# Gathered embeddings, pairwise kernel products and a three-layer scoring network

A Trainium2 kernel in raw Bass, and a series of changes to it. Each change is traced through the code, then its result is given.

The batch of 512 rows is taken as four tiles of 128, two per trip of a two-trip loop that every engine runs. GpSimd gathers 32 embedding fields per tile; the tensor engine transposes them in groups of four into `emb_ps`, and ACT copies them to `emb_t`. For some fields of the later groups, ACT and DVE instead write a rounded part and a remainder to one partition half of `emb_parts`, and SP copies that half to the other by DMA. The tensor engine multiplies by the kernel in 48 units through three `t_ps` buffers, DVE multiplies each unit by the other embeddings into eight `product` buffers, and DVE and ACT sum these into `pij`, for eight units after partial sums by GpSimd. The dense layers run as five tail stages between the units of the following tile, with the last tile's done after the tensor engine's loop; counting semaphores, eight of them started at `SEED` = 96, order everything.

## The inputs

The reference program's inputs, by name, type and shape:

~~~text
dense_ctx: float32 [512, 16]
ids: int32 [512, 32]
tbl_0: float32 [12500, 64]
tbl_1: float32 [12500, 64]
tbl_2: float32 [12500, 64]
tbl_3: float32 [125000, 64]
tbl_4: float32 [1000, 64]
tbl_5: float32 [12500, 64]
tbl_6: float32 [1250, 64]
tbl_7: float32 [1000, 64]
tbl_8: float32 [1250, 64]
tbl_9: float32 [1250, 64]
tbl_10: float32 [12500, 64]
tbl_11: float32 [1000, 64]
tbl_12: float32 [1250, 64]
tbl_13: float32 [125000, 64]
tbl_14: float32 [125000, 64]
tbl_15: float32 [1000, 64]
tbl_16: float32 [1000, 64]
tbl_17: float32 [12500, 64]
tbl_18: float32 [12500, 64]
tbl_19: float32 [1000, 64]
tbl_20: float32 [12500, 64]
tbl_21: float32 [1000, 64]
tbl_22: float32 [1250, 64]
tbl_23: float32 [1000, 64]
tbl_24: float32 [1250, 64]
tbl_25: float32 [1250, 64]
tbl_26: float32 [1250, 64]
tbl_27: float32 [1000, 64]
tbl_28: float32 [1000, 64]
tbl_29: float32 [1250, 64]
tbl_30: float32 [1000, 64]
tbl_31: float32 [1000, 64]
W_top1: float32 [272, 512]
b_top1: float32 [512]
W_top2: float32 [512, 256]
b_top2: float32 [256]
W_top3: float32 [256, 1]
L0_rec_kernel: float32 [64, 496, 64]
L0_rec_W: float32 [256, 496]
L0_rec_b: float32 [256]
~~~

## The kernel

This version passes the check below.

~~~python
from contextlib import ExitStack
import concourse.bass as bass
from concourse import mybir
FIELDS, DIM = 32, 64
PAIRS = FIELDS * (FIELDS - 1) // 2
PAIR_SPLIT = 4
PBLOCK = PAIRS // PAIR_SPLIT
BATCH, ROWS = 512, 128
TILES = BATCH // ROWS
STEPS = TILES // 2
D1, CTX, H1, H2 = 256, 16, 512, 256
GROUP = 4
GROUPS = FIELDS // GROUP
MIXED_FROM = 4
SPLIT_FIELDS = [j for j in range(FIELDS) if j // GROUP >= MIXED_FROM and j % GROUP >= GROUP // 2]
WHOLE_FIELDS = [j for j in range(1, FIELDS) if j not in SPLIT_FIELDS]
MIXED_GROUPS = GROUPS - MIXED_FROM
ACT_SHARE = 0.48
POOL_UNITS = (21, 24, 27, 30, 33, 36, 39, 42)
EARLY_GATHERS = 16
POOL_LEVELS = (32, 16, 8)
POOL_LAG = 5
KCHUNK = 16 * DIM
RAW_BUFFERS = 3
def first_column(j):
    return sum(k for k in WHOLE_FIELDS if k < j and k % 2 == j % 2) * DIM
def first_split_column(j):
    return sum(k for k in SPLIT_FIELDS if k < j) * DIM
KCOLS = max(first_column(j) + j * DIM for j in WHOLE_FIELDS)
KCHUNKS = -(-KCOLS // KCHUNK)
SPLIT_COLS = first_split_column(FIELDS)
def cut_units():
    order = []
    for group in range(GROUPS):
        kinds = [], []
        for j in range(max(1, group * GROUP), (group + 1) * GROUP):
            parts = 1 if j <= 16 else 2 if j < FIELDS - 2 else 3
            edges = [j * c // parts for c in range(parts + 1)]
            kinds[j in SPLIT_FIELDS].extend((j, a, b - a) for a, b in zip(edges, edges[1:]))
        for c in range(max(map(len, kinds))):
            order += [kind[c] for kind in kinds if c < len(kind)]
    return order
UNITS_OF = cut_units()
UNITS = len(UNITS_OF)
SEED = 2 * UNITS
T_BUFFERS = 3
PRODUCT_BUFFERS = 8
assert UNITS % T_BUFFERS == 0 and UNITS % PRODUCT_BUFFERS == 0
TAIL_STAGES = 5
TAIL_PARTS = {14: (0, 0, 4), 19: (1, 0, 1), 20: (1, 1, 2), 24: (2, 0, 1), 25: (2, 1, 2), 27: (2, 2, 3),
              28: (2, 3, 4), 34: (3, 0, 1), 35: (3, 1, 2), 40: (4, 0, 1)}
TAIL_BLOCKS = (PAIR_SPLIT, D1 // 128, H1 // 128, H2 // 128, 1)
LAST_PIJ_AT = 46
LAST_PIJ_BLOCKS = PAIR_SPLIT - 1
def act_pairs(u):
    if u in POOL_UNITS:
        return 0
    pairs = [0 if v in POOL_UNITS else UNITS_OF[v][2] for v in range(u + 1)]
    share = round(sum(pairs) * ACT_SHARE) - round(sum(pairs[:u]) * ACT_SHARE)
    return min(max(1, share), max(1, UNITS_OF[u][2] - 1))
def sums_behind(u):
    own = [u - 1] if u > 1 and u - 1 not in POOL_UNITS else []
    pooled = [u - POOL_LAG] if u - POOL_LAG in POOL_UNITS else []
    return own + pooled + ([u] if u == UNITS - 1 else [])
DVE_ORDER = [v for u in range(UNITS) for v in sums_behind(u)]
ACT_ORDER = [u for u in range(UNITS) if u not in POOL_UNITS]
assert sorted(DVE_ORDER) == list(range(1, UNITS)) and POOL_LAG < PRODUCT_BUFFERS
def summed(order, u):
    if u < 0:
        return summed(order, u + UNITS) - len(order)
    while u >= 0 and u not in order:
        u -= 1
    return order.index(u) + 1 if u >= 0 else 0
ROWS_AT = {2: 3, 6: 4, 14: 5, 21: 6, 29: 7, 37: 0, 41: 1, 45: 2}
FIRST_ROWS_AT = {0: 1, 3: 2, 7: 3, 9: 4, 14: 5, 21: 6, 29: 7, 37: 0, 41: 1, 45: 2}
NEXT_TILE_FROM = 37
ROWS_LAG = 2
ROW_SLOTS = 4
def in_last_pij(v):
    j, i0, _ = UNITS_OF[v]
    return j * (j - 1) // 2 + i0 < LAST_PIJ_BLOCKS * PBLOCK
def begins_group(u):
    group = UNITS_OF[u][0] // GROUP
    return group if u == 0 or UNITS_OF[u - 1][0] // GROUP != group else None
def rows_at(eng, step, h, u, do, lag=0):
    group, first = ROWS_AT.get(u - lag), FIRST_ROWS_AT.get(u - lag)
    if h == 0 and group != first:
        if first is not None:
            with eng.If(step < 1):
                do(step, h, first)
        if group is not None:
            with eng.If(step > 0):
                do(step, h, group)
    elif group is not None and u - lag < NEXT_TILE_FROM:
        do(step, h, group)
    elif group is not None and h == 0:
        do(step, 1, group)
    elif group is not None:
        with eng.If(step < STEPS - 1):
            do(step + 1, 0, group)
def units_through(group):
    if group < 0:
        return units_through(group + GROUPS) - UNITS
    return sum(j // GROUP <= group for j, *_ in UNITS_OF)
SPLIT_AHEAD = 3
SPLIT_LAG = 1
SPLIT_AT = {3 * c: j for c, j in enumerate(SPLIT_FIELDS[SPLIT_AHEAD:])}
def build(nc, tables, ids, k_cols, k_twice, w_pairs, b_pairs, ctx_t, w1, b1, w2, b2, w3, y):
    f32, f32r, i32 = mybir.dt.float32, mybir.dt.float32r, mybir.dt.int32
    ALU, ACT, AX = mybir.AluOpType, mybir.ActivationFunctionType, mybir.AxisListType
    ctx = ExitStack()
    with ctx:
        def sb(name, shape, dt=f32):
            return ctx.enter_context(nc.sbuf_tensor(name, shape, dt))
        def sem(name):
            return ctx.enter_context(nc.semaphore(name))
        k_sb = sb("k_sb", [128, KCOLS])
        ids_sb = sb("ids_sb", [ROWS, TILES + 1, FIELDS], i32)
        rows_id = [sb(f"rows_id{h}", [ROWS, FIELDS], i32) for h in range(2)]
        emb = [sb(f"emb{h}", [ROWS, FIELDS * DIM]) for h in range(2)]
        emb_t = [[sb(f"emb_t{s}{p}", [128, GROUP // 2 * ROWS]) for p in range(2)] for s in range(ROW_SLOTS)]
        emb_parts = [[sb(f"emb_parts{s}{p}", [128, 2, ROWS], f32r) for p in range(2)] for s in range(2)]
        k_raw = [sb(f"k_raw{r}", [128, (FIELDS - 1) * DIM]) for r in range(RAW_BUFFERS)]
        k_split = sb("k_split", [128, SPLIT_COLS], f32r)
        product = [sb(f"product{g}", [ROWS, 16, DIM]) for g in range(PRODUCT_BUFFERS)]
        pij = [sb(f"pij{h}", [ROWS, PAIRS]) for h in range(2)]
        pij_t = sb("pij_t", [PBLOCK, PAIR_SPLIT, ROWS])
        z_t = sb("z_t", [128, D1 // 128, ROWS])
        h1_t = sb("h1_t", [128, H1 // 128, ROWS])
        h2_t = sb("h2_t", [128, H2 // 128, ROWS])
        y_row = sb("y_row", [1, ROWS + BATCH])
        ident = sb("ident", [128, 128])
        w_pairs_sb = sb("w_pairs_sb", [PBLOCK, PAIR_SPLIT, D1])
        b_pairs_sb = sb("b_pairs_sb", [128, D1 // 128])
        ctx_sb = sb("ctx_sb", [CTX, ROWS + BATCH])
        w1z_sb = sb("w1z_sb", [128, D1 // 128, H1])
        w1c_sb = sb("w1c_sb", [CTX, H1])
        b1_sb = sb("b1_sb", [128, H1 // 128])
        w2_sb = sb("w2_sb", [128, H1 // 128, H2])
        b2_sb = sb("b2_sb", [128, H2 // 128])
        w3_sb = sb("w3_sb", [128, H2 // 128])
        t_ps = [ctx.enter_context(nc.psum_tensor(f"t_ps{p}", [ROWS, 16, DIM], f32))
                for p in range(T_BUFFERS)]
        emb_ps = ctx.enter_context(nc.psum_tensor("emb_ps", [128, 512], f32))
        tail_ps = ctx.enter_context(nc.psum_tensor("tail_ps", [128, 512], f32))
        ids_loaded = sem("ids_loaded")
        ids_copied = sem("ids_copied")
        gathered = [[sem(f"gathered{h}_{g}") for g in range(GROUPS)] for h in range(2)]
        k_loaded = [sem(f"k_loaded{c}") for c in range(KCHUNKS)]
        raw_loaded = [sem(f"raw_loaded{r}") for r in range(RAW_BUFFERS)]
        k_hi_ready = sem("k_hi_ready")
        k_split_ready = sem("k_split_ready")
        pool_added = sem("pool_added")
        weights_loaded = sem("weights_loaded")
        zeroed = sem("zeroed")
        ident_ready = sem("ident_ready")
        emb_in_psum = sem("emb_in_psum")
        emb_copied = sem("emb_copied")
        emb_split = sem("emb_split")
        rows_doubled = [sem(f"rows_doubled{s}") for s in range(2)]
        t_ready = sem("t_ready")
        product_ready = sem("product_ready")
        act_summed = sem("act_summed")
        dve_summed = sem("dve_summed")
        tail_mm = sem("tail_mm")
        tail_out = sem("tail_out")
        last_mm = sem("last_mm")
        last_act = sem("last_act")
        last_dve = sem("last_dve")
        y_stored = sem("y_stored")
        gathers_begun = sem("gathers_begun")
        WEIGHTS = [(w_pairs_sb[:, :, :], w_pairs), (b_pairs_sb[:, :], b_pairs),
                   (w1z_sb[:, :, :], w1[0:D1, :].rearrange("(c p) o -> p c o", p=128)),
                   (ctx_sb[:, :], ctx_t), (w1c_sb[:, :], w1[D1:D1 + CTX, :]), (b1_sb[:, :], b1),
                   (w2_sb[:, :, :], w2.rearrange("(c p) o -> p c o", p=128)),
                   (b2_sb[:, :], b2), (w3_sb[:, :], w3)]
        banks = [emb_ps[:, 0:ROWS]]
        banks += [t_ps[c // 2][:, c % 2 * 8:c % 2 * 8 + ROWS // DIM, :].rearrange("p a e -> p (a e)") for c in range(6)]
        banks += [tail_ps[:, 0:ROWS]]
        z_ps, h1_ps, h2_ps = banks[0:2], banks[2:6], banks[6:8]
        assert len(z_ps) == D1 // 128 and len(h1_ps) == H1 // 128 and len(h2_ps) == H2 // 128
        block = ctx.enter_context(nc.Block())
        @block.sync
        def _(sp):
            sp.dma_start(ids_sb[:, 0:TILES, :], ids.rearrange("(t b) f -> b t f", b=ROWS)).then_inc(ids_loaded, 16)
            for c in range(KCHUNKS):
                if c >= 1:
                    sp.wait_ge(gathered[0][min(c - 1, GROUPS - 2)], 16 * GROUP)
                cols = slice(c * KCHUNK, min((c + 1) * KCHUNK, KCOLS))
                sp.dma_start(k_sb[:, cols], k_cols[:, cols]).then_inc(k_loaded[c], 16)
            with sp.Fori(0, STEPS) as step:
                for h in range(2):
                    for c in range(MIXED_GROUPS):
                        slot = (MIXED_FROM + c) % 2
                        sp.wait_ge(emb_split, SEED + (step * 2 + h) * MIXED_GROUPS + c + 1)
                        for p in range(2):
                            own, other = slice(p * DIM, (p + 1) * DIM), slice((1 - p) * DIM, (2 - p) * DIM)
                            parts = emb_parts[slot][p]
                            sp.dma_start(parts[other, :, :].bitcast(f32), parts[own, :, :].bitcast(f32))\
                              .then_inc(rows_doubled[slot], 16)
                        if h == 0 and c == 0:
                            with sp.If(step < 1):
                                for to, of in WEIGHTS:
                                    sp.dma_start(to, of).then_inc(weights_loaded, 16)
            sp.wait_ge(last_act, 7)
            sp.dma_start(y, y_row[:, ROWS:ROWS + BATCH]).then_inc(y_stored, 16)
            sp.wait_ge(y_stored, 16)
        @block.gpsimd
        def _(pool):
            pool.memset(ident[:, :], 0.0).then_inc(ident_ready, 1)
            pool.wait_ge(ident_ready, 1)
            pool.affine_select(out=ident[:, :], in_=ident[:, :], compare_op=ALU.not_equal, fill=1.0,
                               base=0, pattern=[[-1, 128]], channel_multiplier=1).then_inc(ident_ready, 1)
            pool.wait_ge(ids_loaded, 16)
            def begin_gathers(step, h):
                pool.wait_ge(product_ready, SEED + (step * 2 + h - 1) * UNITS)
                pool.tensor_copy(rows_id[h][:, :], ids_sb[:, bass.ds(step * 2 + h, 1), :]
                                 if not isinstance(step, int) else ids_sb[:, step * 2 + h, :])\
                    .then_inc(ids_copied, 1)
                pool.wait_ge(ids_copied, step * 2 + h + 1)
                pool.sem_inc(gathers_begun, 1)
            def gather(h, fields):
                for f in fields:
                    pool.indirect_dma_start(
                        emb[h][:, f * DIM:(f + 1) * DIM], None, tables[f],
                        bass.IndirectOffsetOnAxis(rows_id[h][:, f:f + 1], 0),
                    ).then_inc(gathered[h][f // GROUP], 16)
            def add_products(step, h, u):
                tile, n = step * 2 + h, UNITS_OF[u][2]
                pool.wait_ge(product_ready, SEED + tile * UNITS + u + 1)
                for c, left in enumerate(POOL_LEVELS):
                    begun = (tile * len(POOL_UNITS) + POOL_UNITS.index(u)) * len(POOL_LEVELS) + c
                    terms = product[u % PRODUCT_BUFFERS]
                    if c > 0:
                        pool.wait_ge(pool_added, begun)
                    pool.tensor_tensor(terms[:, 0:n, 0:left], terms[:, 0:n, 0:left],
                                       terms[:, 0:n, left:2 * left], ALU.add).then_inc(pool_added, 1)
            def gather_next(step, h, fields):
                if h == 0:
                    gather(1, fields)
                else:
                    with pool.If(step < STEPS - 1):
                        gather(0, fields)
            begin_gathers(0, 0)
            gather(0, range(FIELDS))
            with pool.Fori(0, STEPS) as step:
                for h in range(2):
                    if h == 0:
                        begin_gathers(step, 1)
                    else:
                        with pool.If(step < STEPS - 1):
                            begin_gathers(step + 1, 0)
                    gather_next(step, h, range(EARLY_GATHERS))
                    each = (FIELDS - EARLY_GATHERS) // len(POOL_UNITS)
                    for c, u in enumerate(POOL_UNITS):
                        add_products(step, h, u)
                        gather_next(step, h, range(EARLY_GATHERS + c * each, EARLY_GATHERS + (c + 1) * each))
        @block.tensor
        def _(pe):
            pe.wait_ge(ident_ready, 2)
            pe.wait_ge(zeroed, 2 * ROW_SLOTS + 1)
            def transpose_rows(step, h, group):
                pe.wait_ge(emb_copied, SEED + (step * 2 + h) * GROUPS + group)
                splits = max(0, group - MIXED_FROM)
                pe.wait_ge(emb_split, SEED + (step * 2 + h) * MIXED_GROUPS + splits)
                pe.wait_ge(gathered[h][group], (step + 1) * 16 * GROUP)
                for m in range(GROUP // 2):
                    at = (group * GROUP + 2 * m) * DIM
                    done = pe.transpose(emb_ps[:, m * ROWS:(m + 1) * ROWS], emb[h][:, at:at + 2 * DIM], ident[:, :])
                done.then_inc(emb_in_psum, 1)
            def tail(tile, before, stage, first, end):
                if first == 0:
                    pe.wait_ge(tail_out, SEED + tile * TAIL_STAGES + stage)
                if stage == 0:
                    pe.wait_ge(dve_summed, SEED + tile * len(DVE_ORDER))
                    pe.wait_ge(act_summed, SEED + tile * len(ACT_ORDER))
                    for c in range(first, end):
                        done = pe.transpose(tail_ps[0:PBLOCK, c * ROWS:(c + 1) * ROWS],
                                            pij[before][:, c * PBLOCK:(c + 1) * PBLOCK], ident[:, :])
                if stage == 1:
                    pe.wait_ge(weights_loaded, 16 * len(WEIGHTS))
                    for o in range(first, end):
                        for c in range(PAIR_SPLIT):
                            done = pe.matmul(tail_ps[:, o * ROWS:(o + 1) * ROWS],
                                             w_pairs_sb[:, c, o * 128:(o + 1) * 128], pij_t[:, c, :],
                                             start=c == 0, stop=c == PAIR_SPLIT - 1)
                if stage == 2:
                    for o in range(first, end):
                        for c in range(D1 // 128):
                            pe.matmul(tail_ps[:, o * ROWS:(o + 1) * ROWS],
                                      w1z_sb[:, c, o * 128:(o + 1) * 128], z_t[:, c, :],
                                      start=c == 0, stop=False)
                        done = pe.matmul(tail_ps[:, o * ROWS:(o + 1) * ROWS],
                                         w1c_sb[:, o * 128:(o + 1) * 128],
                                         ctx_sb[:, bass.ds(tile * ROWS, ROWS)],
                                         start=False, stop=True)
                if stage == 3:
                    for o in range(first, end):
                        for c in range(H1 // 128):
                            done = pe.matmul(tail_ps[:, o * ROWS:(o + 1) * ROWS],
                                             w2_sb[:, c, o * 128:(o + 1) * 128], h1_t[:, c, :],
                                             start=c == 0, stop=c == H1 // 128 - 1)
                if stage == 4:
                    for c in range(H2 // 128):
                        done = pe.matmul(tail_ps[0:1, 0:ROWS], w3_sb[:, c:c + 1], h2_t[:, c, :],
                                         start=c == 0, stop=c == H2 // 128 - 1)
                if end == TAIL_BLOCKS[stage]:
                    done.then_inc(tail_mm, 1)
            transpose_rows(0, 0, 0)
            with pe.Fori(0, STEPS) as step:
                for h in range(2):
                    for u, (j, i0, n) in enumerate(UNITS_OF):
                        rows_at(pe, step, h, u, transpose_rows)
                        group = begins_group(u)
                        if group is not None:
                            pe.wait_ge(emb_copied, SEED + (step * 2 + h) * GROUPS + group + 1)
                            if group >= MIXED_FROM:
                                before = (group - MIXED_FROM) // 2
                                pe.wait_ge(rows_doubled[group % 2],
                                           ((step * 2 + h) * MIXED_GROUPS // 2 + before + 1) * 32)
                        pe.wait_ge(product_ready, SEED + (step * 2 + h) * UNITS + u + 1 - T_BUFFERS)
                        banks = [(a, min(8, n - a)) for a in range(0, n, 8)]
                        place = j % GROUP // 2
                        if j in WHOLE_FIELDS:
                            at = first_column(j) + i0 * DIM
                            for c in range(at // KCHUNK, (at + n * DIM - 1) // KCHUNK + 1):
                                pe.wait_ge(k_loaded[c], 16)
                            for a, w in banks:
                                done = pe.matmul(t_ps[u % T_BUFFERS][:, a:a + w, :],
                                                 emb_t[j // GROUP % ROW_SLOTS][j % 2][:, place * ROWS:(place + 1) * ROWS],
                                                 k_sb[:, at + a * DIM:at + (a + w) * DIM],
                                                 start=True, stop=True)
                        else:
                            at = first_split_column(j) + i0 * DIM
                            pe.wait_ge(k_split_ready, SPLIT_FIELDS.index(j) + 1)
                            for part in range(2):
                                for a, w in banks:
                                    done = pe.matmul(t_ps[u % T_BUFFERS][:, a:a + w, :],
                                                     emb_parts[j // GROUP % 2][j % 2][:, part, :],
                                                     k_split[:, at + a * DIM:at + (a + w) * DIM],
                                                     start=part == 0, stop=part == 1)
                        done.then_inc(t_ready, 1)
                        if u in TAIL_PARTS:
                            tail(step * 2 + h, 1 - h, *TAIL_PARTS[u])
            pe.wait_ge(tail_out, SEED + TILES * TAIL_STAGES)
            early = [max(c for c, v in enumerate(order) if in_last_pij(v)) + 1 for order in (DVE_ORDER, ACT_ORDER)]
            pe.wait_ge(dve_summed, SEED + (TILES - 1) * len(DVE_ORDER) + early[0])
            pe.wait_ge(act_summed, SEED + (TILES - 1) * len(ACT_ORDER) + early[1])
            def transpose_pij(c):
                return pe.transpose(tail_ps[0:PBLOCK, c * ROWS:(c + 1) * ROWS],
                                    pij[1][:, c * PBLOCK:(c + 1) * PBLOCK], ident[:, :])
            def add_z(c):
                for o in range(D1 // 128):
                    done = pe.matmul(z_ps[o], w_pairs_sb[:, c, o * 128:(o + 1) * 128],
                                     pij_t[:, c, :], start=c == 0, stop=c == PAIR_SPLIT - 1)
                return done
            for c in range(LAST_PIJ_BLOCKS):
                done = transpose_pij(c)
            done.then_inc(last_mm, 1)
            pe.wait_ge(last_act, 1)
            pe.wait_ge(product_ready, SEED + TILES * UNITS - T_BUFFERS + 1)
            for c in range(LAST_PIJ_BLOCKS):
                add_z(c)
            pe.wait_ge(dve_summed, SEED + TILES * len(DVE_ORDER))
            pe.wait_ge(act_summed, SEED + TILES * len(ACT_ORDER))
            transpose_pij(LAST_PIJ_BLOCKS).then_inc(last_mm, 1)
            pe.wait_ge(last_act, 2)
            add_z(LAST_PIJ_BLOCKS).then_inc(last_mm, 1)
            pe.wait_ge(product_ready, SEED + TILES * UNITS)
            for o in range(H1 // 128):
                pe.matmul(h1_ps[o], w1c_sb[:, o * 128:(o + 1) * 128], ctx_sb[:, TILES * ROWS:(TILES + 1) * ROWS],
                          start=True, stop=False)
            pe.wait_ge(last_act, 3)
            pe.wait_ge(last_dve, 1)
            for o in range(H1 // 128):
                for c in range(D1 // 128):
                    done = pe.matmul(h1_ps[o], w1z_sb[:, c, o * 128:(o + 1) * 128], z_t[:, c, :],
                                     start=False, stop=c == D1 // 128 - 1)
                done.then_inc(last_mm, 1)
            for c in range(H1 // 128):
                if c % 2 == 0:
                    pe.wait_ge(last_act, 4 + c // 2)
                else:
                    pe.wait_ge(last_dve, 2 + c // 2)
                for o in range(H2 // 128):
                    done = pe.matmul(h2_ps[o], w2_sb[:, c, o * 128:(o + 1) * 128], h1_t[:, c, :],
                                     start=c == 0, stop=c == H1 // 128 - 1)
            done.then_inc(last_mm, 1)
            for c in range(H2 // 128):
                if c % 2 == 0:
                    pe.wait_ge(last_act, 6)
                else:
                    pe.wait_ge(last_dve, 4)
                done = pe.matmul(emb_ps[0:1, 0:ROWS], w3_sb[:, c:c + 1], h2_t[:, c, :],
                                 start=c == 0, stop=c == H2 // 128 - 1)
            done.then_inc(last_mm, 1)
        @block.vector
        def _(dve):
            for s in range(ROW_SLOTS):
                for p in range(2):
                    dve.memset(emb_t[s][p][(1 - p) * DIM:(2 - p) * DIM, :], 0.0).then_inc(zeroed, 1)
            dve.memset(pij[1][:, :], 0.0).then_inc(zeroed, 1)
            def sum_products(step, h, u):
                j, i0, n = UNITS_OF[u]
                tile, n = step * 2 + h, n - act_pairs(u)
                terms = product[u % PRODUCT_BUFFERS][:, 0:n, :]
                if u in POOL_UNITS:
                    done = (tile * len(POOL_UNITS) + POOL_UNITS.index(u) + 1) * len(POOL_LEVELS)
                    dve.wait_ge(pool_added, done)
                    terms = product[u % PRODUCT_BUFFERS][:, 0:n, 0:POOL_LEVELS[-1]]
                dve.wait_ge(product_ready, SEED + tile * UNITS + u + 1)
                q = j * (j - 1) // 2 + i0
                dve.tensor_reduce(pij[h][:, q:q + n], terms, AX.X, ALU.add).then_inc(dve_summed, 1)
            def split_kernel(j):
                c, at = SPLIT_FIELDS.index(j), first_split_column(j)
                dve.wait_ge(k_hi_ready, c + 1)
                low = k_split[DIM:2 * DIM, at:at + j * DIM]
                dve.tensor_tensor(low, k_raw[c % RAW_BUFFERS][DIM:2 * DIM, 0:j * DIM],
                                  low.bitcast(f32), ALU.subtract).then_inc(k_split_ready, 1)
            def split_rows(step, h, group):
                if group < MIXED_FROM:
                    return
                dve.wait_ge(emb_copied, SEED + (step * 2 + h) * GROUPS + group + 1)
                for p in range(2):
                    parts, own = emb_parts[group % 2][p], slice(p * DIM, (p + 1) * DIM)
                    done = dve.tensor_tensor(parts[own, 1, :], emb_ps[own, ROWS:2 * ROWS],
                                             parts[own, 0, :].bitcast(f32), ALU.subtract)
                done.then_inc(emb_split, 1)
            for j in SPLIT_FIELDS[:SPLIT_AHEAD]:
                split_kernel(j)
            with dve.Fori(0, STEPS) as step:
                for h in range(2):
                    dve.wait_ge(tail_mm, SEED + (step * 2 + h - 1) * TAIL_STAGES + 1)
                    for u, (j, i0, n) in enumerate(UNITS_OF):
                        tile, before = step * 2 + h, u - PRODUCT_BUFFERS
                        dve.wait_ge(t_ready, SEED + tile * UNITS + u + 1)
                        dve.wait_ge(act_summed, SEED + tile * len(ACT_ORDER) + summed(ACT_ORDER, before))
                        dve.wait_ge(dve_summed, SEED + tile * len(DVE_ORDER) + summed(DVE_ORDER, before))
                        dve.tensor_tensor(
                            product[u % PRODUCT_BUFFERS][:, 0:n, :], t_ps[u % T_BUFFERS][:, 0:n, :],
                            emb[h][:, i0 * DIM:(i0 + n) * DIM].rearrange("p (i e) -> p i e", e=DIM),
                            ALU.mult).then_inc(product_ready, 1)
                        if ROWS_AT.get(u - ROWS_LAG, 0) >= MIXED_FROM or FIRST_ROWS_AT.get(u - ROWS_LAG, 0) >= MIXED_FROM:
                            rows_at(dve, step, h, u, split_rows, ROWS_LAG)
                        for v in sums_behind(u):
                            sum_products(step, h, v)
                        if h == 0 and u - SPLIT_LAG in SPLIT_AT:
                            with dve.If(step < 1):
                                split_kernel(SPLIT_AT[u - SPLIT_LAG])
            dve.wait_ge(last_mm, 3)
            dve.wait_ge(weights_loaded, 16 * len(WEIGHTS))
            dve.tensor_scalar(z_t[:, 1, :], z_ps[1], b_pairs_sb[:, 1:2], None, ALU.add)\
               .then_inc(last_dve, 1)
            for c in range(1, H1 // 128, 2):
                dve.wait_ge(last_mm, 4 + c)
                dve.tensor_scalar(h1_t[:, c, :], h1_ps[c], b1_sb[:, c:c + 1], 0.0, ALU.add, ALU.max)\
                   .then_inc(last_dve, 1)
            dve.wait_ge(last_mm, 8)
            dve.tensor_scalar(h2_t[:, 1, :], h2_ps[1], b2_sb[:, 1:2], 0.0, ALU.add, ALU.max)\
               .then_inc(last_dve, 1)
        @block.scalar
        def _(act):
            def load_raw(c):
                at, cols = first_split_column(SPLIT_FIELDS[c]), SPLIT_FIELDS[c] * DIM
                act.dma_start(k_raw[c % RAW_BUFFERS][:, 0:cols], k_twice[:, at:at + cols])\
                   .then_inc(raw_loaded[c % RAW_BUFFERS], 16)
            for c in range(RAW_BUFFERS):
                load_raw(c)
            for s in (product_ready, act_summed, dve_summed, t_ready, emb_copied, emb_split, tail_mm, tail_out):
                act.nop().then_inc(s, SEED)
            def copy_rows(step, h, group):
                tile = step * 2 + h
                act.wait_ge(emb_in_psum, tile * GROUPS + group + 1)
                held = group - ROW_SLOTS
                if group >= MIXED_FROM:
                    held = max(held, group - 2 if group - 2 >= MIXED_FROM else group + 2 - GROUPS)
                act.wait_ge(t_ready, SEED + tile * UNITS + units_through(held))
                for p in range(2):
                    own = slice(p * DIM, (p + 1) * DIM)
                    wholes = ROWS if group >= MIXED_FROM else 2 * ROWS
                    done = act.copy(emb_t[group % ROW_SLOTS][p][own, 0:wholes], emb_ps[own, 0:wholes])
                    if group >= MIXED_FROM:
                        done = act.copy(emb_parts[group % 2][p][own, 0, :], emb_ps[own, ROWS:2 * ROWS])
                done.then_inc(emb_copied, 1)
            def split_kernel(j):
                c, at = SPLIT_FIELDS.index(j), first_split_column(j)
                act.wait_ge(raw_loaded[c % RAW_BUFFERS], 16 * (c // RAW_BUFFERS + 1))
                act.copy(k_split[:, at:at + j * DIM], k_raw[c % RAW_BUFFERS][:, 0:j * DIM]).then_inc(k_hi_ready, 1)
                if 1 <= c <= len(SPLIT_FIELDS) - RAW_BUFFERS:
                    act.wait_ge(k_split_ready, c)
                    load_raw(c + RAW_BUFFERS - 1)
            def sum_products(step, h, u):
                j, i0, n = UNITS_OF[u]
                act.wait_ge(product_ready, SEED + (step * 2 + h) * UNITS + u + 1)
                q = j * (j - 1) // 2 + i0
                for i in range(n - act_pairs(u), n):
                    terms = product[u % PRODUCT_BUFFERS][:, i, :]
                    done = act.activation(terms, terms, ACT.Copy, accum_out=pij[h][:, q + i:q + i + 1])
                done.then_inc(act_summed, 1)
            def tail(tile, stage):
                act.wait_ge(tail_mm, SEED + tile * TAIL_STAGES + stage + 1)
                if stage == 0:
                    done = act.copy(pij_t[:, :, :].rearrange("q c b -> q (c b)"), tail_ps[0:PBLOCK, :])
                if stage == 1:
                    act.wait_ge(weights_loaded, 16 * len(WEIGHTS))
                    for o in range(D1 // 128):
                        done = act.activation(z_t[:, o, :], tail_ps[:, o * ROWS:(o + 1) * ROWS],
                                              ACT.Identity, bias=b_pairs_sb[:, o:o + 1])
                if stage == 2:
                    for o in range(H1 // 128):
                        done = act.activation(h1_t[:, o, :], tail_ps[:, o * ROWS:(o + 1) * ROWS],
                                              ACT.Relu, bias=b1_sb[:, o:o + 1])
                if stage == 3:
                    for o in range(H2 // 128):
                        done = act.activation(h2_t[:, o, :], tail_ps[:, o * ROWS:(o + 1) * ROWS],
                                              ACT.Relu, bias=b2_sb[:, o:o + 1])
                if stage == 4:
                    done = act.copy(y_row[:, bass.ds(tile * ROWS, ROWS)] if not isinstance(tile, int) else
                                    y_row[:, tile * ROWS:(tile + 1) * ROWS], tail_ps[0:1, 0:ROWS])
                done.then_inc(tail_out, 1)
            for j in SPLIT_FIELDS[:SPLIT_AHEAD]:
                split_kernel(j)
            copy_rows(0, 0, 0)
            with act.Fori(0, STEPS) as step:
                for h in range(2):
                    for u, (j, i0, n) in enumerate(UNITS_OF):
                        if h == 0 and u in SPLIT_AT:
                            with act.If(step < 1):
                                split_kernel(SPLIT_AT[u])
                        rows_at(act, step, h, u, copy_rows)
                        if h == 1 and u == LAST_PIJ_AT:
                            with act.If(step > STEPS - 2):
                                act.wait_ge(last_mm, 1)
                                act.copy(pij_t[:, 0:LAST_PIJ_BLOCKS, :].rearrange("q c b -> q (c b)"),
                                         tail_ps[0:PBLOCK, 0:LAST_PIJ_BLOCKS * ROWS]).then_inc(last_act, 1)
                        if u not in POOL_UNITS:
                            sum_products(step, h, u)
                        if u in TAIL_PARTS:
                            stage, _, end = TAIL_PARTS[u]
                            if end == TAIL_BLOCKS[stage]:
                                tail(step * 2 + h, stage)
            act.wait_ge(last_mm, 2)
            act.copy(pij_t[:, LAST_PIJ_BLOCKS, :], tail_ps[0:PBLOCK, LAST_PIJ_BLOCKS * ROWS:]).then_inc(last_act, 1)
            act.wait_ge(last_mm, 3)
            act.activation(z_t[:, 0, :], z_ps[0], ACT.Identity, bias=b_pairs_sb[:, 0:1])\
               .then_inc(last_act, 1)
            for c in range(0, H1 // 128, 2):
                act.wait_ge(last_mm, 4 + c)
                act.activation(h1_t[:, c, :], h1_ps[c], ACT.Relu, bias=b1_sb[:, c:c + 1]).then_inc(last_act, 1)
            act.wait_ge(last_mm, 8)
            act.activation(h2_t[:, 0, :], h2_ps[0], ACT.Relu, bias=b2_sb[:, 0:1]).then_inc(last_act, 1)
            act.wait_ge(last_mm, 9)
            act.copy(y_row[:, TILES * ROWS:], emb_ps[0:1, 0:ROWS]).then_inc(last_act, 1)
def kernel(dense_ctx, ids, W_top1, b_top1, W_top2, b_top2, W_top3, L0_rec_kernel, L0_rec_W, L0_rec_b,
           **tbl):
    import numpy as np
    import concourse.bacc as bacc
    from concourse.bass_utils import run_bass_kernel_spmd
    def columns(v):
        return np.ascontiguousarray(np.asarray(v).reshape(-1, 128).T)
    i, j = np.triu_indices(FIELDS, k=1)
    number = {(int(a), int(b)): p for p, (a, b) in enumerate(zip(i, j))}
    order = [number[a, b] for b in range(FIELDS) for a in range(b)]
    kern = np.asarray(L0_rec_kernel)[:, order, :].reshape(DIM, PAIRS * DIM)
    k_cols = np.zeros((128, KCOLS), kern.dtype)
    for f in WHOLE_FIELDS:
        at, q, half = first_column(f), f * (f - 1) // 2 * DIM, f % 2 * DIM
        k_cols[half:half + DIM, at:at + f * DIM] = kern[:, q:q + f * DIM]
    split = [kern[:, f * (f - 1) // 2 * DIM:f * (f + 1) // 2 * DIM] for f in SPLIT_FIELDS]
    k_twice = np.concatenate([np.concatenate(split, axis=1)] * 2)
    w_pairs = np.asarray(L0_rec_W)[:, order].T.reshape(PAIR_SPLIT, PBLOCK, D1).transpose(1, 0, 2)
    ctx_t = np.zeros((CTX, ROWS + BATCH), np.asarray(dense_ctx).dtype)
    ctx_t[:, ROWS:] = np.asarray(dense_ctx).T
    arrays = {f"tbl_{f}": np.asarray(tbl[f"tbl_{f}"]) for f in range(FIELDS)}
    arrays |= {
        "ids": np.asarray(ids), "k_cols": k_cols, "k_twice": k_twice, "w_pairs": np.ascontiguousarray(w_pairs),
        "b_pairs": columns(L0_rec_b), "ctx_t": ctx_t,
        "w1": np.asarray(W_top1), "b1": columns(b_top1), "w2": np.asarray(W_top2),
        "b2": columns(b_top2), "w3": columns(W_top3),
    }
    nc = bacc.Bacc("TRN2", target_bir_lowering=False, num_devices=1)
    given = {name: nc.dram_tensor(name, a.shape, mybir.dt.from_np(a.dtype), kind="ExternalInput").ap()
             for name, a in arrays.items()}
    y = nc.dram_tensor("y", (1, BATCH), mybir.dt.float32, kind="ExternalOutput").ap()
    tables = [given.pop(f"tbl_{f}") for f in range(FIELDS)]
    build(nc, tables, *given.values(), y)
    got = run_bass_kernel_spmd(nc, [arrays], core_ids=[0])
    return got.results[0]["y"].reshape(BATCH, 1)
~~~

## The check

Each version is built for the chip and then run in the instruction-level simulator with its race detector on. The run must end, and the outputs must be finite and agree with the reference within bounds. A version can fail by a data race (a PSUM bank conflict among them), a semaphore race, a deadlock, NaN or inf, wrong values, a read of memory that it has not written, or a refusal by the build. The simulator fills memory that was never written with NaN and refuses most reads of bytes that still belong to an earlier tile.

## Change 1, to the kernel above

~~~diff
--- before.py
+++ after.py
@@ -11,7 +11,7 @@
 D1, CTX, H1, H2 = 256, 16, 512, 256
 GROUP = 4
 GROUPS = FIELDS // GROUP
-MIXED_FROM = 4
+MIXED_FROM = 5
 SPLIT_FIELDS = [j for j in range(FIELDS) if j // GROUP >= MIXED_FROM and j % GROUP >= GROUP // 2]
 WHOLE_FIELDS = [j for j in range(1, FIELDS) if j not in SPLIT_FIELDS]
 MIXED_GROUPS = GROUPS - MIXED_FROM
@@ -82,6 +82,8 @@
 def begins_group(u):
     group = UNITS_OF[u][0] // GROUP
     return group if u == 0 or UNITS_OF[u - 1][0] // GROUP != group else None
+def in_slot(group):
+    return [g for g in range(MIXED_FROM, GROUPS) if g % 2 == group % 2]
 def rows_at(eng, step, h, u, do, lag=0):
     group, first = ROWS_AT.get(u - lag), FIRST_ROWS_AT.get(u - lag)
     if h == 0 and group != first:
@@ -315,9 +317,9 @@
                         if group is not None:
                             pe.wait_ge(emb_copied, SEED + (step * 2 + h) * GROUPS + group + 1)
                             if group >= MIXED_FROM:
-                                before = (group - MIXED_FROM) // 2
-                                pe.wait_ge(rows_doubled[group % 2],
-                                           ((step * 2 + h) * MIXED_GROUPS // 2 + before + 1) * 32)
+                                slot = in_slot(group)
+                                doubled = (step * 2 + h) * len(slot) + slot.index(group) + 1
+                                pe.wait_ge(rows_doubled[group % 2], doubled * 32)
                         pe.wait_ge(product_ready, SEED + (step * 2 + h) * UNITS + u + 1 - T_BUFFERS)
                         banks = [(a, min(8, n - a)) for a in range(0, n, 8)]
                         place = j % GROUP // 2
@@ -473,7 +475,8 @@
                 act.wait_ge(emb_in_psum, tile * GROUPS + group + 1)
                 held = group - ROW_SLOTS
                 if group >= MIXED_FROM:
-                    held = max(held, group - 2 if group - 2 >= MIXED_FROM else group + 2 - GROUPS)
+                    slot = in_slot(group)
+                    held = max(held, group - 2 if group != slot[0] else slot[-1] - GROUPS)
                 act.wait_ge(t_ready, SEED + tile * UNITS + units_through(held))
                 for p in range(2):
                     own = slice(p * DIM, (p + 1) * DIM)
~~~

The change moves the first mixed group from 4 to 5 and derives both the `rows_doubled` count on the tensor engine and the `held` group in `copy_rows` from a new list, `in_slot`. Two things are to be checked: whether each `rows_doubled` wait counts exactly the doublings its slot has received through that group, and whether SP issues the `WEIGHTS` loads without needing work that follows the tensor engine's `weights_loaded` wait.

SP takes `slot = (MIXED_FROM + c) % 2` for c = 0, 1, 2, so groups 5 and 7 fill slot 1 and group 6 fills slot 0. Each group issues two DMAs that add 16 each. In tile t slot 1 has therefore received 64t + 32 through group 5 and 64t + 64 through group 7, and slot 0 has 32t + 32 through group 6. `in_slot` gives [5, 7] and [6], so `doubled` is 2t + 1, 2t + 2 and t + 1; times 32, each wait is exactly that total. Group 7 cannot add early: its `held` is 5, so ACT first awaits 30 units, the end of group 5.

The tensor engine waits on `weights_loaded` after issuing unit 19. Beyond tile 0's gathers, awaited before its loop, SP needs only `emb_split` at 97, which DVE raises for group 5 after multiplying unit 16. That split needs ACT's `copy_rows` at unit 14, which needs the transpose issued before unit 14 and `t_ready` at 103, seven units. All of it lies before unit 19, so the weights load and the wait ends.

Verdict: it passes the check.

Result: the version passed the check.

## Change 2, to the kernel above

~~~diff
--- before.py
+++ after.py
@@ -82,6 +82,8 @@
 def begins_group(u):
     group = UNITS_OF[u][0] // GROUP
     return group if u == 0 or UNITS_OF[u - 1][0] // GROUP != group else None
+def in_slot(group):
+    return [g for g in range(MIXED_FROM, GROUPS) if g % 2 == group % 2]
 def rows_at(eng, step, h, u, do, lag=0):
     group, first = ROWS_AT.get(u - lag), FIRST_ROWS_AT.get(u - lag)
     if h == 0 and group != first:
@@ -102,7 +104,7 @@
     if group < 0:
         return units_through(group + GROUPS) - UNITS
     return sum(j // GROUP <= group for j, *_ in UNITS_OF)
-SPLIT_AHEAD = 3
+SPLIT_AHEAD = 2
 SPLIT_LAG = 1
 SPLIT_AT = {3 * c: j for c, j in enumerate(SPLIT_FIELDS[SPLIT_AHEAD:])}
 def build(nc, tables, ids, k_cols, k_twice, w_pairs, b_pairs, ctx_t, w1, b1, w2, b2, w3, y):
@@ -473,7 +475,8 @@
                 act.wait_ge(emb_in_psum, tile * GROUPS + group + 1)
                 held = group - ROW_SLOTS
                 if group >= MIXED_FROM:
-                    held = max(held, group - 2 if group - 2 >= MIXED_FROM else group + 2 - GROUPS)
+                    slot = in_slot(group)
+                    held = max(held, group - 2 if group != slot[0] else slot[-1] - GROUPS)
                 act.wait_ge(t_ready, SEED + tile * UNITS + units_through(held))
                 for p in range(2):
                     own = slice(p * DIM, (p + 1) * DIM)
~~~

The change lowers `SPLIT_AHEAD` from 3 to 2, so one more kernel split runs inside the loop, and computes `held` in `copy_rows` from a new list, `in_slot`. Two things are to be checked: whether every in-loop `split_kernel` raises `k_split_ready` before a unit needs it and refills `k_raw` only after its last reader, and whether the new `held` names the previous user of each `emb_parts` slot.

There are eight split fields, and `SPLIT_AT` becomes {0: 22, 3: 23, 6: 26, 9: 27, 12: 30, 15: 31}. DVE runs these at units 1, 4, 7, 10, 13 and 16, raising `k_split_ready` to 3 through 8. The first units that read those fields are 23, 27, 31, 35, 39 and 45; fields 18 and 19 are split before the loop.

For c = 1 to 5, ACT reloads the `k_raw` buffer of split c - 1 only after `act.wait_ge(k_split_ready, c)`, when DVE has finished that split, which itself followed ACT's copy. In the loop these waits stand at units 0, 3, 6 and 9. The splits awaited ran before the loop or at DVE units 1, 4 and 7, whose row groups 0, 1 and 2 ACT copied before the loop and at units 0 and 3. No circle forms.

`in_slot` is [4, 6] or [5, 7]. Groups 6 and 7 get `held` 4 and 5, that is 22 and 30 units. Groups 4 and 5 get -2 and -1, the previous tile's groups 6 and 7, and `max` raises these to 0 and 1, later counts in the present tile. Every earlier reader is covered.

Verdict: it passes the check.

Result: the version passed the check.

## Change 3, on top of change 1

~~~diff
--- before.py
+++ after.py
@@ -11,7 +11,7 @@
 D1, CTX, H1, H2 = 256, 16, 512, 256
 GROUP = 4
 GROUPS = FIELDS // GROUP
-MIXED_FROM = 5
+MIXED_FROM = 4
 SPLIT_FIELDS = [j for j in range(FIELDS) if j // GROUP >= MIXED_FROM and j % GROUP >= GROUP // 2]
 WHOLE_FIELDS = [j for j in range(1, FIELDS) if j not in SPLIT_FIELDS]
 MIXED_GROUPS = GROUPS - MIXED_FROM
@@ -104,7 +104,7 @@
     if group < 0:
         return units_through(group + GROUPS) - UNITS
     return sum(j // GROUP <= group for j, *_ in UNITS_OF)
-SPLIT_AHEAD = 3
+SPLIT_AHEAD = 2
 SPLIT_LAG = 1
 SPLIT_AT = {3 * c: j for c, j in enumerate(SPLIT_FIELDS[SPLIT_AHEAD:])}
 def build(nc, tables, ids, k_cols, k_twice, w_pairs, b_pairs, ctx_t, w1, b1, w2, b2, w3, y):
@@ -475,8 +475,7 @@
                 act.wait_ge(emb_in_psum, tile * GROUPS + group + 1)
                 held = group - ROW_SLOTS
                 if group >= MIXED_FROM:
-                    slot = in_slot(group)
-                    held = max(held, group - 2 if group != slot[0] else slot[-1] - GROUPS)
+                    held = max(held, group - 2 if group - 2 >= MIXED_FROM else group + 2 - GROUPS)
                 act.wait_ge(t_ready, SEED + tile * UNITS + units_through(held))
                 for p in range(2):
                     own = slice(p * DIM, (p + 1) * DIM)
~~~

The change returns `MIXED_FROM` to 4, lowers `SPLIT_AHEAD` to 2, and restores the earlier `held` formula in `copy_rows` while the tensor engine keeps its `in_slot` count. Two things are to be checked: whether the restored `held` and the `in_slot` count agree on each `emb_parts` slot's previous user and doublings, and whether the in-loop `split_kernel` calls raise `k_split_ready` before the units that wait on it.

With `MIXED_FROM = 4`, slot 0 serves groups 4 and 6 and slot 1 serves groups 5 and 7. `held` is 4 for group 6 and 5 for group 7, so ACT overwrites after 22 and 30 units, the last readers of groups 4 and 5. For groups 4 and 5, `group + 2 - GROUPS` is -2 and -1, the previous tile's groups 6 and 7; `max` with `group - ROW_SLOTS` gives 0 and 1, which lies later still.

`in_slot` lists the same pairs, so in tile t `doubled` is 2t + 1 and then 2t + 2. SP adds 32 per group, two groups per slot and tile, so the waits 64t + 32 and 64t + 64 are exact.

`SPLIT_AHEAD = 2` leaves fields 22, 23, 26, 27, 30 and 31 for ACT units 0, 3, 6, 9, 12 and 15, and DVE finishes each one unit later, the last at unit 16. The tensor engine asks for them from units 23, 27, 31, 35, 39 and 45. ACT's own refill waits at units 0 to 9 ask only for splits that DVE makes by unit 7, whose row groups ACT copies by unit 3, so none of them waits on later work.

Verdict: it passes the check.

Result: the version passed the check.

## Change 4, on top of change 2

~~~diff
--- before.py
+++ after.py
@@ -11,7 +11,7 @@
 D1, CTX, H1, H2 = 256, 16, 512, 256
 GROUP = 4
 GROUPS = FIELDS // GROUP
-MIXED_FROM = 4
+MIXED_FROM = 5
 SPLIT_FIELDS = [j for j in range(FIELDS) if j // GROUP >= MIXED_FROM and j % GROUP >= GROUP // 2]
 WHOLE_FIELDS = [j for j in range(1, FIELDS) if j not in SPLIT_FIELDS]
 MIXED_GROUPS = GROUPS - MIXED_FROM
~~~

The change moves the first mixed group from 4 to 5, which leaves three mixed groups per tile, and alters no other line. Two things are to be checked: whether the tensor engine's `rows_doubled` wait, with `MIXED_GROUPS // 2` in it, equals the doublings of that slot in every tile, and whether `held` in `copy_rows` covers the last reads of the `emb_parts` slot being overwritten.

SP adds 32 to `rows_doubled[1]` for group 5 and again for group 7, and 32 to `rows_doubled[0]` for group 6. The tensor engine waits for `((step * 2 + h) * MIXED_GROUPS // 2 + before + 1) * 32` with `MIXED_GROUPS` = 3. In tile 0 this gives 32, 32 and 64 for groups 5, 6 and 7, all exact.

In tile 1, 3 // 2 is 1, so group 5 waits for 64, a count tile 0 already left. Its own doublings carry slot 1 from 64 to 96. The other waits do not help: `emb_copied` covers ACT's half, and `emb_split` at 100, awaited before group 6 is transposed, is what lets SP start the DMAs. Unit 23, the first of field 22, thus reads `emb_parts[1][0]` without a wait that covers the DMA writing its other half.

`held` does cover the overwrites: groups 5, 6 and 7 wait for 7, 11 and 30 units. A fault of another kind comes later: in tile 2 group 6 waits for 128 where slot 0 has 96. The tile 1 read races first.

Verdict: it fails with a data race.

Result: the version failed with a data race.

~~~text
RaceCondition: Single-core race (core 0)
READ(emb_parts10) without proper synchronization with prior op WRITE(emb_parts10) that updates rows_doubled1 to 80, but this READ only waited on rows_doubled1 >= 64. The prior op is SDMA packets on HWDGE queue of SP (qSPDynamicHW) engines 0,1,2,3,4,5,6,7,8,9,10,11,12,13,14,15 (#27 on engine 0).
Prior Instruction I-118 :  SP DMACopy wait:S[emb_split]>=R[SP_tmp_115] out=[dt.float32@emb_parts10_set+16384:[[256, 64], [1, 256]]] in=[dt.float32@emb_parts10_set:[[256, 64], [1, 256]]] queue=qSPDynamicHW mode=Copy oob_is_err=True cce_op=AluOpType.bypass single_packet=False ant_dge_precooked=False  update:S[rows_doubled1]+=16
[cut]
~~~

## Change 5, on top of change 1

~~~diff
--- before.py
+++ after.py
@@ -11,7 +11,7 @@
 D1, CTX, H1, H2 = 256, 16, 512, 256
 GROUP = 4
 GROUPS = FIELDS // GROUP
-MIXED_FROM = 5
+MIXED_FROM = 6
 SPLIT_FIELDS = [j for j in range(FIELDS) if j // GROUP >= MIXED_FROM and j % GROUP >= GROUP // 2]
 WHOLE_FIELDS = [j for j in range(1, FIELDS) if j not in SPLIT_FIELDS]
 MIXED_GROUPS = GROUPS - MIXED_FROM
~~~

The change moves the first mixed group from 5 to 6, leaving two mixed groups, one per `emb_parts` slot, and four split fields. Two things are to be checked: whether the `in_slot` waits protect a slot that a single group reuses every tile, and whether the `emb_split` that SP awaits before loading `WEIGHTS` can be raised before the tensor engine waits on `weights_loaded`.

`in_slot(6)` is [6] and `in_slot(7)` is [7], so `doubled` is t + 1 in tile t and the wait is 32t + 32. SP gives each slot two DMAs of 16 per tile, which is the same count. `held` becomes max(2, -2) = 2 and max(3, -1) = 3, so ACT awaits 11 and 15 units of the present tile. The slot's last readers belong to the previous tile, so both waits protect it.

SP issues the `WEIGHTS` DMAs only after `emb_split` reaches 97. DVE first raises it in `split_rows` for group 6: `ROWS_AT` has 21: 6, and `ROWS_LAG` puts the call at unit 23, behind that unit's `t_ready` wait of 120. The tensor engine, after unit 19, enters tail stage 1 in tile 0 and waits for `weights_loaded` at 144. `t_ready` then stands at 116.

DVE stops at unit 20, needing 117. The tensor engine cannot issue unit 20, nor group 6's transpose before unit 21, until the weights arrive; SP cannot load them until DVE passes unit 23. The circle is closed, and ACT and GpSimd stop behind `product_ready`.

Verdict: it deadlocks.

Result: the version deadlocked.

~~~text
DeadlockException: Deadlock detected!
simulate(): machine quiescent with 30 timeline(s) still parked — deadlock:
  core 0 I-1098: parked on DeviceAcquire { device: Engine { engine: PE, component: WAIT_STAGE }, role: OTHER, parts: DeviceParts { mask: 65535, mode: 0 } }
  core 0 I-1098: parked on SemWait { wait: SyncWait { sync_type: semaphore, id: 137, ant_name: Some("weights_loaded"), wait_mode: sem_ge_imm, wait_value: Some(144), wait_reg: None }, receive_overhead_ns: 29 }
  core 0 I-1099: parked on DeviceAcquire { device: Engine { engine: PE, component: WAIT_STAGE }, role: OTHER, parts: DeviceParts { mask: 65535, mode: 0 } }
  core 0 I-1100: parked on DeviceAcquire { device: Engine { engine: PE, component: WAIT_STAGE }, role: OTHER, parts: DeviceParts { mask: 65535, mode: 0 } }
[cut]
~~~
